# Multi-pass graph neural network: edge gathers, window sums, node updates

A Trainium2 kernel in raw Bass, and a series of changes to it. Each change is traced through the code, then its result is given.

Node features sit in `x` and edge sums in `acc`, both handled in chunks of 512 columns that rotate over four chains of SBUF and PSUM buffers (the fast path also uses side sets). In each of seven edge passes the Pool queue gathers table rows by `idx` into four `rows` slots, the vector engine builds one-hot masks over 112-node windows, TensorE contracts them into `ps_a`, and the vector engine adds the result to `acc`. After each pass a node step on TensorE, ScalarE and VectorE turns `acc` and `x` into the next table, which the sync queue stores to DRAM. Counting semaphores order the engines: `s_chunk` admits a chunk to its chain, `s_tab` and `s_stored` track the tables, `s_idx` the gathers, `s_agg` and `s_accdone` the sums. A runtime flag picks a fast path with one round per pass, or a path that loops over rounds and shifts the windows.

## The inputs

The reference program's inputs, by name, type and shape:

~~~text
x: float32 [12500, 64]
src: int32 [212500]
dst: int32 [212500]
edge_attr_16: float32 [212500, 16]
L0_gnn_W_in: float32 [64, 64]
L0_gnn_b_in: float32 [64]
L0_gnn_l1_W: float32 [128, 64]
L0_gnn_l1_b: float32 [64]
L0_gnn_l2_W: float32 [64, 1]
L0_gnn_l2_b: float32 [1]
L0_gnn_gcn_W: float32 [3, 64, 64]
L0_gnn_gcn_b: float32 [3, 64]
L2_gnn_W1: float32 [144, 64]
L2_gnn_b1: float32 [64]
L2_gnn_W2: float32 [64, 64]
L2_gnn_b2: float32 [64]
L2_gnn_Wu: float32 [128, 64]
L2_gnn_bu: float32 [64]
L3_gnn_W1: float32 [64, 64]
L3_gnn_b1: float32 [64]
L3_gnn_W2: float32 [64, 64]
L3_gnn_b2: float32 [64]
~~~

## The kernel

This version passes the check below. Parts that the changes do not touch are left out, as marked.

~~~python
from contextlib import ExitStack, nullcontext
import concourse.bass as bass
from concourse import mybir
P = 128
F = 64
F32 = mybir.dt.float32
BF16 = mybir.dt.bfloat16
I32 = mybir.dt.int32
ALU = mybir.AluOpType
ACT = mybir.ActivationFunctionType
AX_X = mybir.AxisListType.X
ds = bass.ds
DA = 16
WIN = P - DA
TG = 8
SLOTS = 4
CH = 512
EPS = 1e-5
CHAINS = 4
ROWS = 98
PHASE = 8
LAG = 3
FAR = 1.0e6
def sizes(n_nodes, n_edges):
    np_ = -(-(n_nodes + WIN) // CH) * CH
    ng = -(-n_edges // (P * TG * SLOTS)) * SLOTS
    return np_, ng, ng + SLOTS
def gnn_kernel(nc, t, out):
    N, E = t["n_nodes"], t["n_edges"]
    NP, NG, NGP = sizes(N, E)
    NCH = NP // CH
    NB = CH // P
    HI = NP // P
    ITERS = NG // SLOTS
    GE = TG * P
    assert NCH <= ITERS and NG % PHASE == 0 and PHASE == 2 * SLOTS
    BODIES = NG // PHASE
    BESIDE = BODIES - LAG
    assert 0 < BESIDE <= NCH <= BESIDE + LAG
    ctx = ExitStack()
    with ctx:
        def sb(name, shape, dt=F32):
            return ctx.enter_context(nc.sbuf_tensor(name, shape, dt))
        def ps(name, shape, dt=F32):
            return ctx.enter_context(nc.psum_tensor(name, shape, dt))
        def sem(name):
            return ctx.enter_context(nc.semaphore(name))
        def dram(name, shape):
            return nc.dram_tensor(name, shape, F32, kind="Internal").ap()
# ... lines 50 to 113 left out
        w2b = sb("w2b", [F + 2, F])
        wu = sb("wu", [F + 1, 2, F])
        w3 = sb("w3", [F, 2, F])
        bcol = sb("bcol", [F, 7])
        l2w = sb("l2w", [P, F])
        l2b = sb("l2b", [P, 1])
        l1b = sb("l1b", [P, F])
        b1 = sb("b1", [P, F])
        def halves(ring, slots):
            return [ring[:, n, h:h + TG // 2, :].rearrange("p a b -> p (a b)")
                    for n in range(slots) for h in (0, TG // 2)]
        spare = halves(hot, SLOTS) + halves(rows, SLOTS) + halves(whot, 2)
        assert len(spare) >= 4 * CHAINS and TG * P == 2 * CH
        T_ = [a[:, 0:NB * 3 * F].rearrange("p (b c) -> p b c", b=NB) for a in
              (hotT0[:, :, :].rearrange("p a b -> p (a b)"), spare_t[:, 0:GE], spare_t[:, GE:2 * GE],
               act_out[:, :, :, :].rearrange("p a b c -> p (a b c)"))]
        E_, S_, V_, L_ = ([spare[b * CHAINS + w][0:F, :] for w in range(CHAINS)] for b in range(4))
# ... lines 131 to 135 left out
        A_ = [ps_t[:, 0:512], ps_e[:, 0, :], ps_a[:, 0, :], ps_hx[:, 0, :]]
        B_ = [ps_t[:, 512:1024], ps_e[:, 1, :], ps_a[:, 1, :], ps_hx[:, 1, :]]
        BY_HOT, BY_ATTR, BY_WHOT = CHAINS, CHAINS + 1, CHAINS + 2
        hot_h, whot_h = halves(hot, 2), halves(whot, 2)
        for ring in (hot_h, [spare_t[:, 0:CH]] * 4, whot_h):
            for n, buf in enumerate((E_, S_, V_, L_)):
                buf.append(ring[n][0:F, :])
            T_.append(side_rows[:, :, :])
        A_ += [A_[0], ps_hx[:, 0, :], ps_hx[:, 0, :]]
        B_ += [B_[0], ps_hx[:, 1, :], ps_hx[:, 1, :]]
        def blocks(bank, width):
            return bank[:, 0:NB * width].rearrange("p (b c) -> p b c", b=NB)
        s_w = sem("weights_loaded")
        s_x = sem("x_loaded")
        s_e = sem("edges_loaded")
        s_cst = sem("consts_made")
        s_clear = sem("acc_and_x_rows_zeroed")
# ... lines 153 to 205 left out
        PASSES = (GATE, GCN1, GCN2, SUM, MLP, HOP1, HOP2)
        END = len(PASSES)
        DST_PASSES = (GATE, MLP)
        ROOTS, COUNT = GCN1, GCN2
        WEIGHTED = (GATE, GCN1, GCN2, SUM, HOP1, HOP2)
        MADE = {
# ... lines 212 to 218 left out
        def made(name, p, c):
            return c + (sum(NCH for q in MADE[name] if q < p) + 1)
        def side_chain(p):
            return {GATE: BY_ATTR, MLP: BY_WHOT}.get(p, BY_HOT)
# ... lines 223 to 233 left out
        def chains(eng, body, start=0, peel=False):
            def step(first, n, nth):
                turns = [body(first + w, w, nth) for w in range(n)]
                while turns:
                    turns = [g for g in turns if next(g, body) is not body]
            if start:
                assert NCH - start <= CHAINS
                return step(start, NCH - start, 0)
            if peel:
                step(0, CHAINS, 0)
            with eng.Fori(1 if peel else 0, NCH // CHAINS) as i:
                step(i * CHAINS, CHAINS, i)
            if NCH % CHAINS:
                step(NCH // CHAINS * CHAINS, NCH % CHAINS, NCH // CHAINS)
        def turns_of(w):
            return (NCH - w + CHAINS - 1) // CHAINS
        def stored_by(w, p, fast):
            if not fast:
                return 16 * turns_of(w) * (p + 1)
            return 16 * (turns_of(w) + p * (1 if w < NCH - BESIDE else 0))
        def stored_by2(w, p, fast):
            if p == GATE or not fast:
                return 16 * turns_of(w) * (DST_PASSES.index(p) + 1)
            return 16 * (turns_of(w) + (1 if w < NCH - BESIDE else 0))
        def side_by(p):
            return 16 * BESIDE * (p + (1 if p >= MLP else 0))
        def both(eng, regs, program):
            with eng.If(regs[1] == 1):
                program(True, 1)
            with eng.Else():
                program(False, regs[0])
        def each_round(eng, fast, R):
            return nullcontext(0) if fast else eng.Fori(0, R)
        def gathered(p, fast, i):
            return ((p * ITERS if fast else 0) + i + 1) * (16 * TG)
        def counts_at_zero(eng, fast, q):
            if not fast:
                wait_apart(eng, s_counted_back, q + 1)
        def counted(eng, fast, value):
            return value if fast else eng.snap(value)
        def wait_apart(eng, name, value):
            eng.wait_ge(name, value)
            eng.sem_inc(s_passed[eng.engine], 1)
        def cols(c):
            return ds(c * CH, CH)
        def blk(c, b):
            return ds(c * CH + b * P, P)
        @block.sync
        def _(sp):
            def bc(ap, n):
                return ap.rearrange("(a n) -> a n", a=1).broadcast_to([P, n])
            l = [(w_in[0:F, :], t["L0_gnn_W_in"]), (wcat[:, 0:F], t["L0_gnn_l1_W"][0:F, :]),
                 (wcat[:, F:2 * F], t["L0_gnn_gcn_W"][0, :, :]), (wcat[:, 2 * F:], t["L0_gnn_l1_W"][F:2 * F, :]),
                 (gcn_w[:, 0, :], t["L0_gnn_gcn_W"][1, :, :]), (gcn_w[:, 1, :], t["L0_gnn_gcn_W"][2, :, :]),
                 (w1a[:, 0:F], t["L2_gnn_W1"][0:F, :]), (w1a[:, F:], t["L2_gnn_W1"][F:2 * F, :]),
                 (win[WIN:P, 0, :], t["L2_gnn_W1"][2 * F:2 * F + DA, :]),
                 (win[WIN:P, 1, :], t["L2_gnn_W1"][2 * F:2 * F + DA, :]), (w2b[0:F, :], t["L2_gnn_W2"]),
                 (w2b[F:F + 1, :], t["L2_gnn_b2"].rearrange("(a n) -> a n", a=1)),
                 (wu[0:F, 0, :], t["L2_gnn_Wu"][0:F, :]), (wu[0:F, 1, :], t["L2_gnn_Wu"][F:2 * F, :]),
                 (w3[:, 0, :], t["L3_gnn_W1"]), (w3[:, 1, :], t["L3_gnn_W2"]),
                 (bcol[:, :], t["bias_cols"]),
                 (l2w[:, :], bc(t["L0_gnn_l2_W"].rearrange("a b -> (a b)"), F)), (l2b[:, :], bc(t["L0_gnn_l2_b"], 1)),
                 (l1b[:, :], bc(t["L0_gnn_l1_b"], F)), (b1[:, :], bc(t["L2_gnn_b1"], F))]
            sp.dma_start(x[0:F, :], t["xT"]).then_inc(s_x, 16)
            sp.dma_start(src[:, :], t["src_cols"]).then_inc(s_e, 16)
            sp.dma_start(dloc[:, :].bitcast(I32), t["dst_cols"]).then_inc(s_e, 16)
            sp.dma_start(rows[0:NG // 2, 0:2, :, :].rearrange("p a b c -> p (a b c)").bitcast(I32),
                         t["dst_groups"]).then_inc(s_e, 16)
            sp.wait_ge(s_cst, 3)
            for o, i in l:
                sp.dma_start(o, i).then_inc(s_w, 16)
            assert len(l) + 1 == n_w
            sp.wait_ge(s_prep, 1)
            sp.dma_start(span_dram[0, :].rearrange("(p k) -> p k", k=2), low[:, :]).then_inc(s_span_out, 16)
            sp.dma_start(span_dram[1, :].rearrange("(p k) -> p k", k=2), high[:, :]).then_inc(s_span_out, 16)
            sp.wait_ge(s_span_out, 32)
            sp.dma_start(base0[:, :], bc(span_dram[0, :], NG)).then_inc(s_span_in, 16)
            sp.dma_start(span[:, :], bc(span_dram[1, :], NG)).then_inc(s_span_in, 16)
            def body(c, w, nth, p):
                table = tab_gate if p == GATE else out if p == END else tab[p]
                width = 2 * F if p == GATE else F
                done, done2 = (s_stored[w], s_stored2[w]) if w < CHAINS else (s_side, s_side)
                sp.wait_ge(s_tab, made(s_tab, p, c))
                sp.dma_start(table[ds(c * CH, CH), :].rearrange("(b p) f -> p b f", p=P),
                             T_[w][:, :, 0:width]).then_inc(done, 16)
                if p in DST_PASSES:
                    sp.dma_start(tab_dst[DST_PASSES.index(p)][ds(c * CH, CH), :].rearrange("(b p) f -> p b f", p=P),
                                 T_[w][:, :, width:width + F]).then_inc(done2, 16)
                yield
            chains(sp, lambda c, w, nth: body(c, w, nth, GATE))
            sp.wait_ge(s_rounds, 1)
            regs = [sp.value_load(rounds[0:1, n:n + 1], min_val=1 - n, max_val=(N // WIN + 2, 1)[n]) for n in range(2)]
            def program(fast, R):
                for p in PASSES[1:] + (END,):
                    if fast:
                        with sp.Fori(0, BESIDE) as c:
                            next(body(c, side_chain(p - 1), c, p))
                    chains(sp, lambda c, w, nth, p=p: body(c, w, nth, p), start=BESIDE if fast else 0)
                for w in range(CHAINS):
                    sp.wait_ge(s_stored[w], stored_by(w, END, fast))
                if fast:
                    sp.wait_ge(s_side, side_by(END))
            both(sp, regs, program)
        @block.gpsimd
        def _(pool):
# ... lines 339 to 343 left out
            pool.wait_ge(s_cst, 3)
            nc.gpsimd.iota(iota_i[:, :], [[1, P]], base=0, channel_multiplier=0).then_inc(s_cst, 1)
            pool.wait_ge(s_cst, 4)
            nc.gpsimd.iota(eidx[:, :], [[P, TG]], base=(NG - SLOTS) * GE, channel_multiplier=1).then_inc(s_cst, 1)
            pool.wait_ge(s_cst, 5)
            nc.gpsimd.iota(two_i[:, :], [[0, 1]], base=-F, channel_multiplier=1).then_inc(s_cst, 1)
            pool.wait_ge(s_cst, 6)
            nc.gpsimd.iota(reach_i.rearrange("p (a b) -> p a b", b=PHASE), [[CH, BODIES], [0, PHASE]], base=-(LAG - 1) * CH, channel_multiplier=0)\
# ... lines 352 to 369 left out
                                    compare_op=ALU.not_equal, fill=1.0, base=-F,
                                    pattern=[[0, F]], channel_multiplier=1).then_inc(s_cst, 1)
            pool.wait_ge(s_cst, 14)
            nc.gpsimd.memset(x[F:P, :], 0.0).then_inc(s_clear, 1)
            pool.wait_ge(s_clear, 1)
            nc.gpsimd.memset(acc[:, :], 0.0).then_inc(s_clear, 1)
            pool.wait_ge(s_clear, 2)
            def gathers(p, fast, R):
                table = tab_gate if p == GATE else tab[p]
                width = 2 * F if p == GATE else F
                with each_round(pool, fast, R) as r:
                    q = counted(pool, fast, r + R * p)
                    with pool.Fori(0, ITERS) as i:
                        for u in range(SLOTS):
                            wait_apart(pool, s_idx, q * (NG + SLOTS) + i * SLOTS + (u + 1))
                            for j in range(TG):
                                nc.gpsimd.indirect_dma_start(
                                    rows[:, u, j, 0:width], None, table,
                                    bass.IndirectOffsetOnAxis(idx[:, u, j:j + 1], 0)).then_inc(s_gather[u], 16)
                    if not fast:
                        wait_apart(pool, s_agg, (q + 1) * (NG + 1))
                        for u in range(SLOTS):
                            pool.wait_ge(s_gather[u], ITERS * 16 * TG)
                        pool.inc_swdge_sem(s_gather, [ITERS * 16 * TG] * SLOTS, mode="sub")
                        pool.sem_inc(s_counted_back, 1)
            pool.wait_ge(s_rounds, 1)
            regs = [pool.value_load(rounds[0:1, n:n + 1], min_val=1 - n, max_val=(N // WIN + 2, 1)[n]) for n in range(2)]
            def program(fast, R):
                if not fast:
                    pool.sem_inc(s_counted_back, 1)
                for p in PASSES:
                    for w in range(CHAINS):
                        pool.wait_ge(s_stored[w], stored_by(w, p, fast))
                    if fast and p > 0:
                        pool.wait_ge(s_side, side_by(p))
                    gathers(p, fast, R)
            both(pool, regs, program)
        @block.tensor
        def _(pe):
# ... lines 409 to 411 left out
            pe.wait_ge(s_x, 16)
            pe.wait_ge(s_clear, 1)
            def transposes(i, u, kq):
                pe.wait_ge(s_hot, kq * (NG + 1) + (i * SLOTS + u + 1))
                for j in range(TG):
                    last = nc.tensor.transpose(ps_t[0:WIN, j * P:(j + 1) * P], hot[:, u % SLOTS, j, 0:WIN], ident[:, :])
                last.then_inc(s_tp, 1)
# ... lines 419 to 429 left out
            def add_edges(u, lhs, rhs, m=0, rows=F):
                for j in range(TG):
                    last = mm(ps_a[m:m + rows, u % 2, 0:WIN], lhs(j), rhs(j), start=j == 0, stop=j == TG - 1)
                return last
            def message_sums(u, count):
                pe.wait_ge(s_relu, count)
                add_edges(u, lambda j: act_out[:, u % 2, j, :], lambda j: hot[:, u, j, 0:WIN]).then_inc(s_agg, 1)
            def sums(p, i, u, r, fast, nth_w):
# ... lines 438 to 443 left out
                if p == GATE:
                    last = add_edges(u, lambda j: onesm[:, u % 2, j, :], lambda j: hot[:, u, j, 0:WIN], F, 2)
                last.then_inc(s_agg, 1)
                if p == COUNT:
                    pe.wait_ge(s_lohi, r * NG + k + 1)
                    for j in range(TG):
                        last = mm(ps_h[:, 0:HI], lo_hot[:, j, :], hi_hot[:, j, :], start=j == 0, stop=j == TG - 1)
                    last.then_inc(s_hist, 1)
            def to_table(w, c, p, s_in, inb, weights, width):
                wait_apart(pe, s_in, made(s_in, p, c))
                for b in range(NB):
                    last = mm(blocks(B_[w], width)[:, b, :], inb[:, b * P:(b + 1) * P], weights, start=True, stop=True)
                return last
            def norm(w, c, p, cmat):
                wait_apart(pe, s_xin, made(s_xin, p, c))
                mm(A_[w][0:F, :], cmat, L_[w], start=True, stop=True).then_inc(s_xc, 1)
                yield
                wait_apart(pe, s_sq, made(s_sq, p, c))
                mm(B_[w][0:F, :], mean[:, :], S_[w], start=True, stop=True).then_inc(s_var, 1)
                yield
            def spread(w, c, which):
                mm(B_[w][0:F, :], rowsel[:, which, :], acc[0:ROWS, cols(c)], start=True, stop=True).then_inc(s_row, 1)
            def back(w, c, p):
                wait_apart(pe, s_tab, made(s_tab, p, c))
                for b in range(NB):
                    last = mm(A_[w][0:F, b * P:(b + 1) * P], T_[w][:, b, 0:F], ident[:, :], start=True, stop=True)
                last.then_inc(s_back, 1)
            def node(c, w, nth, p):
                eye = ident[0:F, 0:F]
                if p in (MLP, HOP1, HOP2, END):
                    if w >= CHAINS:
                        wait_apart(pe, s_final, c + ((p - 1) * BESIDE + 1))
                    else:
                        wait_apart(pe, s_chunk, made(s_chunk, p, c))
                if p == GATE:
                    wait_apart(pe, s_chunk, made(s_chunk, p, c))
                    mm(A_[w][0:F, :], w_in[:, :], x[0:F + 1, cols(c)], start=True, stop=True).then_inc(s_mm, 1)
                    yield
                    to_table(w, c, p, s_emb, E_[w], wcat[:, 0:2 * F], 2 * F)
                    for b in range(NB):
                        last = mm(blocks(A_[w], F)[:, b, :], E_[w][:, b * P:(b + 1) * P], wcat[:, 2 * F:],
                                  start=True, stop=True)
                    last.then_inc(s_tabps, 1)
                    yield
                elif p in (GCN1, GCN2):
                    yield
                    to_table(w, c, p, s_emb, E_[w], gcn_w[:, p - 1, :], F).then_inc(s_tabps, 1)
                    for _ in range(7):
                        yield
                elif p == SUM:
                    yield
                    yield from norm(w, c, p, center4[:, :])
                    wait_apart(pe, s_std, made(s_std, p, c))
                    spread(w, c, 0)
                    yield
                    yield
                    to_table(w, c, p, s_y, E_[w], eye, F).then_inc(s_tabps, 1)
                    for _ in range(3):
                        yield
                elif p == MLP:
# ... lines 504 to 507 left out
                    yield
                    to_table(w, c, p, s_y, E_[w], w1a[:, :], 2 * F).then_inc(s_tabps, 1)
                    for _ in range(3):
                        yield
                elif p == HOP1:
                    mm(A_[w][0:F, :], w2b[:, :], acc[0:F + 2, cols(c)], start=True, stop=True).then_inc(s_mm, 1)
                    mm(B_[w][0:F, :], rowsel_x[:, :], x[0:F + 1, cols(c)], start=True, stop=True).then_inc(s_row, 1)
                    yield
                    yield
                    wait_apart(pe, s_agg0, made(s_agg0, p, c))
                    mm(A_[w][0:F, :], wu[:, 0, :], x[0:F + 1, cols(c)], start=True, stop=False)
                    mm(A_[w][0:F, :], wu[0:F, 1, :], E_[w], start=False, stop=True).then_inc(s_mm2, 1)
                    yield
                    yield from norm(w, c, p, center[:, :])
                    to_table(w, c, p, s_y, E_[w], eye, F).then_inc(s_tabps, 1)
                    yield
                    back(w, c, p)
# ... lines 525 to 540 left out
                else:
# ... lines 542 to 548 left out
                    yield
                    to_table(w, c, p, s_y, E_[w], eye, F).then_inc(s_tabps, 1)
                    yield
                    yield
            chains(pe, lambda c, w, nth: node(c, w, nth, GATE))
            pe.wait_ge(s_prep, 2)
            pe.wait_ge(s_rounds, 1)
            regs = [pe.value_load(rounds[0:1, n:n + 1], min_val=1 - n, max_val=(N // WIN + 2, 1)[n]) for n in range(2)]
            def program(fast, R):
                for p in PASSES:
                    with each_round(pe, fast, R) as r:
                        counts_at_zero(pe, fast, counted(pe, fast, r + R * p))
                        kq = counted(pe, fast, r + R * DST_PASSES.index(p) if p in DST_PASSES else 0)
                        nth_w = counted(pe, fast, r + R * WEIGHTED.index(p) if p in WEIGHTED else 0)
                        if p in DST_PASSES:
                            transposes(0, 0, kq)
                            expand(p, 0, 0, r, kq)
                        def group(i, u):
                            if p in DST_PASSES:
                                transposes(i, u + 1, kq)
                            if p == MLP:
                                message_sums((u - 1) % SLOTS, r * (NG + 1) + (i * SLOTS + u + 1))
                            if p in DST_PASSES:
                                expand(p, i, u + 1, r, kq)
                            if p != MLP:
                                sums(p, i, u, r, fast, nth_w)
                        if fast:
                            beside(pe, p, group, node)
                        else:
                            with pe.Fori(0, ITERS) as i:
                                for u in range(SLOTS):
                                    group(i, u)
                        if p == MLP:
                            message_sums(SLOTS - 1, (r + 1) * (NG + 1))
                    pe.wait_ge(s_accdone, p + 1)
                    chains(pe, lambda c, w, nth, p=p: node(c, w, nth, p + 1), start=BESIDE if fast else 0)
            both(pe, regs, program)
        @block.scalar
        def _(act):
            A = nc.scalar.activation
            act.wait_ge(s_w, 16 * (n_w - 1))
            R = None
            def load_dst(p, b_load, u, n_expr):
                act.dma_start(win[0:WIN, u % 2, :], tab_dst[DST_PASSES.index(p)][ds(b_load, WIN), :]).then_inc(s_win[u % 2], 16)
                if p == MLP:
                    act.dma_start(hotT[u % 2][WIN:P, :, :].rearrange("p a b -> p (a b)"),
                                  t["attrT"][:, ds(n_expr * GE, GE)]).then_inc(s_attr[u % 2], 16)
            def copy_transposed(u):
                A(hotT[u % 2][0:WIN, :, :].rearrange("p a b -> p (a b)"), ps_t[0:WIN, :], ACT.Copy).then_inc(s_tc, 1)
            def norm(w, c, p):
                act.wait_ge(s_xc, made(s_xc, p, c))
                A(S_[w], A_[w][0:F, :], ACT.Square).then_inc(s_sq, 1)
                yield
                act.wait_ge(s_var, made(s_var, p, c))
                A(V_[w], B_[w][0:F, :], ACT.Sqrt, bias=eps_col[:, :]).then_inc(s_std, 1)
                yield
            def node(c, w, nth, p):
                if p in (GCN1, GCN2):
                    if w >= CHAINS:
                        wait_apart(act, s_final, c + ((p - 1) * BESIDE + 1))
                    else:
                        wait_apart(act, s_chunk, made(s_chunk, p, c))
                if p in (GATE, HOP1):
                    yield
                if p == GATE:
                    act.wait_ge(s_mm, made(s_mm, p, c))
                    A(E_[w], A_[w][0:F, :], ACT.Identity, bias=bcol[:, 0:1]).then_inc(s_emb, 1)
                    yield
                elif p in (GCN1, GCN2):
                    A(E_[w], acc[0:F, cols(c)], ACT.Relu, bias=bcol[:, p:p + 1]).then_inc(s_emb, 1)
                    for _ in range(8):
                        yield
                elif p == HOP1:
                    yield
                    act.wait_ge(s_mm2, made(s_mm2, p, c))
                    A(S_[w], A_[w][0:F, :], ACT.Relu, bias=bcol[:, 4:5]).then_inc(s_h, 1)
                    yield
                    yield from norm(w, c, p)
                    for _ in range(3):
                        yield
                elif p == SUM:
                    yield
                    yield from norm(w, c, p)
                    for _ in range(5):
                        yield
                elif p == MLP:
                    yield
                    yield
                    yield from norm(w, c, p)
                    for _ in range(4):
                        yield
                elif p == END:
                    for _ in range(3):
                        yield
                    yield from norm(w, c, p)
                    for _ in range(3):
                        yield
# ... lines 646 to 648 left out
            def root(nth, c):
                act.wait_ge(s_deg, nth + 1)
                A(x[96:98, cols(c)], acc[96:98, cols(c)], ACT.Sqrt).then_inc(s_root, 1)
# ... lines 652 to 668 left out
                            def group(i, u):
                                k = i * SLOTS + u
                                b = act.value_load(base_i[0:1, ds(i * SLOTS + (u + 3), 1)], min_val=0, max_val=N)
                                act.wait_ge(s_ex, kq * (NG + 1) + k + 1)
                                load_dst(p, b, u, i * SLOTS + (u + 2))
                                act.wait_ge(s_tp, kq * (NG + 1) + k + 2)
                                copy_transposed(u + 1)
                                if p == GATE:
                                    act.wait_ge(s_logit, kq * NG + k + 1)
                                    A(sig[:, u % 2, :], logit[:, u % 2, :], ACT.Sigmoid, bias=l2b[:, 0:1]).then_inc(s_sig, 1)
                                else:
                                    act.wait_ge(s_pre, r * NG + k + 1)
                                    A(act_out[:, u % 2, :, :], pre[:, :, :], ACT.Relu).then_inc(s_relu, 1)
# ... lines 682 to 711 left out
                        chains(act, lambda c, w, nth, p=p: node(c, w, nth, p + 1), start=BESIDE if fast else 0)
            both(act, regs, program)
        @block.vector
        def _(dve):
            V = nc.vector
            V.memset(token[:, :], 0.0).then_inc(s_chunk, CHAINS)
            dve.wait_ge(s_e, 48)
            g2 = rows[0:NG // 2, 0:2, :, :].rearrange("p a b c -> p a (b c)").bitcast(I32)
            V.tensor_reduce(low[:, :], g2, AX_X, ALU.min)
            V.tensor_reduce(high[:, :], g2, AX_X, ALU.max).then_inc(s_prep, 1)
            V.tensor_copy(dst[:, :], dloc[:, :].bitcast(I32))
            V.tensor_copy(gate[:, :], src[:, :])
            dve.drain()
            V.tensor_tensor(notself[:, :], gate[:, :], dst[:, :], ALU.not_equal)
            dve.drain()
            V.memset(gate[:, :], 0.0)
            dve.wait_ge(s_cst, 14)
            V.tensor_copy(iota[:, :], iota_i[:, :])
            V.tensor_copy(plus[:, :], two_i[:, :])
            V.memset(eps_col[:, :], EPS)
            for g in range(NG - SLOTS, NG):
                c0 = g * TG
                dve.drain()
# ... lines 735 to 737 left out
                dve.drain()
                V.tensor_tensor(notself[:, c0:c0 + TG], notself[:, c0:c0 + TG], pad_ok[:, :], ALU.mult)
                V.tensor_tensor(dst[:, c0:c0 + TG], dst[:, c0:c0 + TG], pad_far[:, :], ALU.add)
            V.memset(dst[:, NG * TG:NGP * TG], -FAR)
            V.tensor_tensor(center[:, :], ident[0:F, 0:F], mean[:, :], ALU.subtract)
            dve.drain()
            V.tensor_scalar(center4[:, :], center[:, :], 0.25, None, ALU.mult).then_inc(s_prep, 1)
            V.memset(onesm[:, :, :, :], 1.0)
            V.memset(base[:, :], 0.0)
            V.memset(zeros[:, :], 0.0)
            dve.drain()
            dve.wait_ge(s_span_in, 32)
            V.tensor_tensor(span[:, :], span[:, :], base0[:, :], ALU.subtract)
            dve.drain()
            V.tensor_reduce(spanm[:, :], span[:, :], AX_X, ALU.max)
            dve.drain()
            V.tensor_copy(span[:, :], reach_i[:, :])
# ... lines 755 to 764 left out
            V.tensor_copy(rounds[:, 1:2], slack[:, :])
            V.tensor_copy(rounds[:, 0:1], spanm[:, :]).then_inc(s_rounds, 1)
            dve.wait_ge(s_w, 16 * (n_w - 1))
            dve.wait_ge(s_x, 16)
            dve.wait_ge(s_rounds, 1)
            regs = [dve.value_load(rounds[0:1, n:n + 1], min_val=1 - n, max_val=(N // WIN + 2, 1)[n]) for n in range(2)]
            def set_idx(k_expr, slot):
                V.tensor_copy(idx[:, slot, :], src[:, ds(k_expr, TG)]).then_inc(s_idx, 1)
            def norm_end(w, c, p, o):
                dve.wait_ge(s_std, made(s_std, p, c))
                V.reciprocal(L_[w], V_[w])
                yield
                dve.drain()
                return V.tensor_tensor(o, A_[w][0:F, :], L_[w], ALU.mult)
            def free_rows(w, c, p, nth, fast):
                dve.wait_ge(s_tabps, made(s_tabps, p, c))
                if p == GATE:
                    if type(nth) is not int or nth > 0:
                        wait_apart(dve, s_stored[w], nth * 16)
                        wait_apart(dve, s_stored2[w], nth * 16)
                elif w < CHAINS:
                    wait_apart(dve, s_stored[w], nth * 16 + stored_by(w, p - 1, fast))
                    if p in DST_PASSES:
                        wait_apart(dve, s_stored2[w], nth * 16 + stored_by2(w, GATE, fast))
            def final(w, c, p):
                if w >= CHAINS:
                    dve.drain()
                    V.memset(token[:, CHAINS:CHAINS + 1], 0.0).then_inc(s_final, 1)
            def finish(w, c, p):
                dve.drain()
                if w >= CHAINS:
                    dve.wait_ge(s_side, side_by_chunk(p, c))
                V.memset(token[:, w:w + 1], 0.0).then_inc(s_chunk, 1)
            def side_by_chunk(p, c):
                per = 32 if p == MLP else 16
                return c * per + (side_by(p - 1) + per)
            def each_node(v, width):
                return v.rearrange("p (a f) -> p a f", a=1).broadcast_to([P, NB, width])
            def clear(c):
                V.tensor_copy(acc[0:F, cols(c)], zeros[:, :])
            def node(c, w, nth, p, fast=False):
                xc, ac = x[0:F, cols(c)], acc[0:F, cols(c)]
                A, B = A_[w][0:F, :], B_[w][0:F, :]
                final(w, c, p)
                if p == GATE:
                    free_rows(w, c, p, nth, fast)
                    V.tensor_copy(T_[w][:, :, 0:2 * F], blocks(B_[w], 2 * F))
                    V.tensor_tensor(T_[w][:, :, 2 * F:], blocks(A_[w], F), each_node(l1b[:, :], F), ALU.add).then_inc(s_tab, 1)
                    V.scalar_tensor_tensor(xc, xc, 4.0, E_[w], ALU.mult, ALU.add)
                    finish(w, c, p)
                    yield
                elif p in (GCN1, GCN2):
                    yield
                    yield
                    free_rows(w, c, p, nth, fast)
                    V.tensor_copy(T_[w][:, :, 0:F], blocks(B_[w], F)).then_inc(s_tab, 1)
                    V.tensor_tensor(xc, xc, E_[w], ALU.add)
                    clear(c)
# ... lines 823 to 826 left out
                elif p == SUM:
                    V.scalar_tensor_tensor(L_[w], ac, bcol[:, 3:4], xc, ALU.add, ALU.add).then_inc(s_xin, 1)
                    yield
                    yield
# ... lines 831 to 833 left out
                    dve.drain()
                    dve.wait_ge(s_row, made(s_row, p, c))
                    V.tensor_tensor(E_[w], xc, B, ALU.mult).then_inc(s_y, 1)
                    clear(c)
                    yield
                    free_rows(w, c, p, nth, fast)
                    V.tensor_copy(T_[w][:, :, 0:F], blocks(B_[w], F)).then_inc(s_tab, 1)
                    yield
                    finish(w, c, p)
                    yield
                elif p == MLP:
                    yield
                    dve.wait_ge(s_row, made(s_row, p, c))
                    V.tensor_tensor(S_[w], ac, B, ALU.mult)
                    dve.drain()
                    V.tensor_tensor(L_[w], S_[w], xc, ALU.add).then_inc(s_xin, 1)
                    clear(c)
                    yield
                    yield
                    yield
                    (yield from norm_end(w, c, p, E_[w])).then_inc(s_y, 1)
                    dve.drain()
                    V.tensor_copy(xc, E_[w])
# ... lines 857 to 890 left out
                else:
# ... lines 892 to 894 left out
                    yield
                    dve.wait_ge(s_mm, made(s_mm, p, c))
                    V.tensor_scalar(S_[w], A, bcol[:, 6:7], None, ALU.add)
                    dve.drain()
                    V.scalar_tensor_tensor(V_[w], S_[w], 0.01, S_[w], ALU.mult, ALU.max)
                    dve.drain()
                    V.tensor_tensor(L_[w], V_[w], xc, ALU.add).then_inc(s_xin, 1)
                    yield
                    yield
                    yield
                    (yield from norm_end(w, c, p, E_[w])).then_inc(s_y, 1)
                    yield
                    free_rows(w, c, p, nth, fast)
                    V.tensor_copy(T_[w][:, :, 0:F], blocks(B_[w], F)).then_inc(s_tab, 1)
                    finish(w, c, p)
                    yield
                if p in (HOP1, HOP2):
# ... lines 912 to 914 left out
                    V.tensor_tensor(T_[w][:, :, 0:F], blocks(B_[w], F),
                                    inv_out[:, ds(c * NB, NB)].rearrange("p (b a) -> p b a", a=1).broadcast_to([P, NB, F]),
                                    ALU.mult).then_inc(s_tab, 1)
                    if p == HOP2:
                        yield
                    yield
                    wait_apart(dve, s_back, made(s_back, p, c))
                    V.tensor_copy(ac, A)
                    finish(w, c, p)
                    yield
            def onehot(o, k, weight=None):
                for j in range(TG):
                    if weight is None:
                        last = V.tensor_scalar(o[:, j, 0:WIN], iota[:, 0:WIN], dloc[:, ds(k * TG + j, 1)], None, ALU.is_equal)
                    else:
                        last = V.tensor_scalar(o[:, j, 0:WIN], iota[:, 0:WIN], dloc[:, ds(k * TG + j, 1)],
                                               weight[:, ds(k * TG + j, 1)], ALU.is_equal, ALU.mult)
                return last
            def start_round(p, fast, r, q):
                dve.drain()
                V.tensor_tensor(dloc[:, :].rearrange("p (g t) -> p g t", t=TG),
                                dst[:, :].rearrange("p (g t) -> p g t", t=TG),
                                base[:, 1:1 + NGP].rearrange("p (g a) -> p g a", a=1).broadcast_to([P, NGP, TG]),
                                ALU.subtract)
                dve.drain()
                V.tensor_copy(base_i[:, :], base[:, :]).then_inc(s_base, 1)
                if p == COUNT:
                    V.memset(hist[:, :], 0.0)
                if p == MLP:
                    wait_apart(dve, s_stored[CHAINS - 1], stored_by(CHAINS - 1, p, fast))
                    wait_apart(dve, s_stored2[CHAINS - 1], stored_by2(CHAINS - 1, p, fast))
                    V.memset(hot[:, SLOTS - 1, :, :], 0.0)
                    V.memset(act_out[:, 1, :, :], 0.0).then_inc(s_relu, 1)
                else:
                    V.memset(ps_a[:, 1, 0:WIN], 0.0).then_inc(s_agg, 1)
                for u in range(SLOTS - 1):
                    set_idx(u * TG, u)
                if p in DST_PASSES:
                    onehot(hot[:, 0, :, :], 0).then_inc(s_hot, 1)
                wait_apart(dve, s_base, q + 1)
            def end_round(p, q, g_rows):
                b = dve.value_load(base_i[0:1, NG:NG + 1], min_val=0, max_val=N)
                dve.drain()
                dve.wait_ge(s_agg, (q + 1) * (NG + 1))
                V.tensor_tensor(acc[0:g_rows, ds(b, WIN)], acc[0:g_rows, ds(b, WIN)],
                                ps_a[0:g_rows, (SLOTS - 1) % 2, 0:WIN], ALU.add)
                V.tensor_copy(idx[:, SLOTS - 1, :], src[:, 0:TG]).then_inc(s_idx, 1)
                dve.drain()
                V.tensor_scalar(base[:, 1:1 + NG], base[:, 1:1 + NG], float(WIN), float(N), ALU.add, ALU.min)
            def roots(c, nth):
                sl = cols(c)
                V.tensor_scalar(acc[96:98, sl], acc[64:66, sl], plus[64:66, :], 1.0, ALU.add, ALU.max).then_inc(s_deg, 1)
                V.tensor_scalar(x[64:65, sl], acc[64:65, sl], 1e-6, None, ALU.add)
                yield
                dve.drain()
                V.reciprocal(x[64:65, sl], x[64:65, sl])
                yield
                dve.wait_ge(s_root, nth + 1)
                V.reciprocal(acc[96:98, sl], x[96:98, sl])
                dve.drain()
                V.tensor_scalar(x[96:98, sl], acc[64:66, sl], plus[64:66, :], 1.0, ALU.add, ALU.min)
                yield
                dve.drain()
                V.tensor_tensor(acc[96:98, sl], acc[96:98, sl], x[96:98, sl], ALU.mult)
                yield
            def edge_pass(p, fast, R):
                if p == COUNT:
                    for w in range(CHAINS):
                        dve.wait_ge(s_stored[w], stored_by(w, p, fast))
                g_rows = F + 2 if p == GATE else F
                dve.drain()
                V.tensor_copy(base[:, 1:1 + NG], base0[:, :])
                with each_round(dve, fast, R) as r:
                    q = counted(dve, fast, r + R * p)
                    kq = counted(dve, fast, r + R * DST_PASSES.index(p)) if p in DST_PASSES else 0
                    start_round(p, fast, r, q)
                    counts_at_zero(dve, fast, q)
                    def group(i, u):
                        k = i * SLOTS + u
                        b = dve.value_load(base_i[0:1, ds(k, 1)], min_val=0, max_val=N)
                        if p in DST_PASSES:
# ... lines 996 to 1002 left out
                            if p == MLP:
                                last.then_inc(s_pre, 1)
                            else:
                                dve.drain()
# ... lines 1007 to 1009 left out
                                dve.drain()
                                V.tensor_reduce(logit[:, u % 2, :], pre[:, :, :], AX_X, ALU.add).then_inc(s_logit, 1)
                        dve.drain()
                        dve.wait_ge(s_agg, q * (NG + 1) + k + 1)
# ... lines 1014 to 1076 left out
                                for u in range(SLOTS):
                                    group(i, u)
                    else:
                        with dve.Fori(0, ITERS) as i:
                            for u in range(SLOTS):
                                group(i, u)
                    end_round(p, q, g_rows)
                if p == COUNT:
                    dve.drain()
                    V.tensor_scalar(hist[:, :], hist[:, :], 1.0, None, ALU.add)
                V.memset(inwin[:, 0:1], 0.0).then_inc(s_accdone, 1)
            chains(dve, lambda c, w, nth: node(c, w, nth, GATE), peel=True)
            dve.wait_ge(s_clear, 2)
            def program(fast, R):
                for p in PASSES:
                    edge_pass(p, fast, R)
                    if p == SUM:
                        dve.wait_ge(s_outroot, 1)
                        V.reciprocal(inv_out[:, :], hist[:, :])
                    dve.drain()
                    chains(dve, lambda c, w, nth, p=p: node(c, w, nth, p + 1, fast), start=BESIDE if fast else 0)
            both(dve, regs, program)
_W = ["L0_gnn_W_in", "L0_gnn_l1_W", "L0_gnn_l1_b", "L0_gnn_l2_W", "L0_gnn_l2_b", "L0_gnn_gcn_W",
      "L2_gnn_W1", "L2_gnn_b1", "L2_gnn_W2", "L2_gnn_b2", "L2_gnn_Wu", "L3_gnn_W1", "L3_gnn_W2"]
def kernel(**inputs):
# ... lines 1102 to 1108 left out
    def cols(v, m, mode):
        return np.ascontiguousarray(np.pad(v, (0, m * per - e), mode=mode).reshape(-1, P).T)
# ... lines 1111 to 1123 left out
    t = {k: nc.dram_tensor(f"in_{k}", v.shape, mybir.dt.from_np(v.dtype), kind="ExternalInput").ap()
         for k, v in arrays.items()}
    t["n_nodes"], t["n_edges"] = n, e
    out = nc.dram_tensor("out_0", (np_, F), F32, kind="ExternalOutput").ap()
# ... lines 1128 to 1131 left out
~~~

## The check

Each version is built for the chip and then run in the instruction-level simulator with its race detector on. The run must end, and the outputs must be finite and agree with the reference within bounds. A version can fail by a data race (a PSUM bank conflict among them), a semaphore race, a deadlock, NaN or inf, wrong values, a read of memory that it has not written, or a refusal by the build. The simulator fills memory that was never written with NaN and refuses most reads of bytes that still belong to an earlier tile.

## Change 1, to the kernel above

~~~diff
--- before.py
+++ after.py
@@ -768,6 +768,7 @@
             dve.wait_ge(s_x, 16)
             dve.wait_ge(s_rounds, 1)
             regs = [dve.value_load(rounds[0:1, n:n + 1], min_val=1 - n, max_val=(N // WIN + 2, 1)[n]) for n in range(2)]
+            V.memset(token[:, :], 0.0).then_inc(s_chunk, CHAINS)
             def set_idx(k_expr, slot):
                 V.tensor_copy(idx[:, slot, :], src[:, ds(k_expr, TG)]).then_inc(s_idx, 1)
             def norm_end(w, c, p, o):
@@ -778,11 +779,7 @@
                 return V.tensor_tensor(o, A_[w][0:F, :], L_[w], ALU.mult)
             def free_rows(w, c, p, nth, fast):
                 dve.wait_ge(s_tabps, made(s_tabps, p, c))
-                if p == GATE:
-                    if type(nth) is not int or nth > 0:
-                        wait_apart(dve, s_stored[w], nth * 16)
-                        wait_apart(dve, s_stored2[w], nth * 16)
-                elif w < CHAINS:
+                if p > 0 and w < CHAINS:
                     wait_apart(dve, s_stored[w], nth * 16 + stored_by(w, p - 1, fast))
                     if p in DST_PASSES:
                         wait_apart(dve, s_stored2[w], nth * 16 + stored_by2(w, GATE, fast))
@@ -811,7 +808,12 @@
                     V.tensor_copy(T_[w][:, :, 0:2 * F], blocks(B_[w], 2 * F))
                     V.tensor_tensor(T_[w][:, :, 2 * F:], blocks(A_[w], F), each_node(l1b[:, :], F), ALU.add).then_inc(s_tab, 1)
                     V.scalar_tensor_tensor(xc, xc, 4.0, E_[w], ALU.mult, ALU.add)
-                    finish(w, c, p)
+                    yield
+                    if w == 0:
+                        dve.drain()
+                    dve.wait_ge(s_stored[w], nth * 16 + 16)
+                    dve.wait_ge(s_stored2[w], nth * 16 + 16)
+                    V.memset(token[:, w:w + 1], 0.0).then_inc(s_chunk, 1)
                     yield
                 elif p in (GCN1, GCN2):
                     yield
@@ -1085,8 +1087,7 @@
                     dve.drain()
                     V.tensor_scalar(hist[:, :], hist[:, :], 1.0, None, ALU.add)
                 V.memset(inwin[:, 0:1], 0.0).then_inc(s_accdone, 1)
-            chains(dve, lambda c, w, nth: node(c, w, nth, GATE), peel=True)
-            dve.wait_ge(s_clear, 2)
+            chains(dve, lambda c, w, nth: node(c, w, nth, GATE))
             def program(fast, R):
                 for p in PASSES:
                     edge_pass(p, fast, R)
~~~

The change adds a second `token` memset raising `s_chunk` by `CHAINS`, reworks how the GATE branch waits for stores and frees its chunk, and drops `peel=True` and the vector engine's wait on `s_clear`. Two things are to be checked: whether `s_chunk` admits a chunk only once its chain's buffers are free, and whether the first accumulation into `acc` is ordered after its zeroing.

The first full `token` memset raises `s_chunk` to 4, and the added one, issued ahead of the GATE chains, raises it to 8. TensorE's GATE step waits for `made(s_chunk, p, c)`, which is c + 1. Chunk 4, the second turn of chain 0, needs 5, so it is admitted with no chunk freed. Its first matmul writes `A_[w][0:F, :]`, and `A_[0]` is `ps_t[:, 0:512]`, one 2 KiB bank. For chunk 0 the vector engine reads that bank through `blocks(A_[w], F)`. The read raises `s_tab`, which TensorE's GATE step does not wait for; `s_chunk` is raised for it by a later `token` memset, behind two store waits. The matmul's own wait has already passed, so TensorE can write the bank while VectorE reads it. The Trainium skill's PSUM page says that such a meeting raises a collision error and is not arbitrated.

Adds into `acc` begin in `program`, after the GATE chains. `pool.wait_ge(s_clear, 2)` still precedes every gather, and off the fast path `counts_at_zero` waits for a count raised behind it. The bank in `ps_t` is met earlier.

Verdict: it fails with a data race.

Result: the version failed with a data race.

~~~text
PsumBankConflict: PSUM bank conflict (core 0): PE WRITE(ps_t) and the earlier DVE READ(ps_t) both use PSUM bank 0, partitions 0-31, and nothing orders them: the earlier instruction is DVE instruction #45 and engine PE is only synchronized with DVE instructions through #43. Two engines may not access one 2048-byte PSUM bank within the same 32-partition quadrant at the same time, reads included and whether or not their bytes overlap (here partitions 0-127 on DVE and 0-63 on PE): the bank is one single-ported RAM per partition and the hardware does not arbitrate. On trn2 the NEFF runs to completion and NRT reports TRAINIUM_NC_ERROR_TYPE_PSUM_COLLISION (NRT_EXEC_COMPLETED_WITH_ERR, code 1004), a colliding read can return corrupted data and a colliding Activation or DVE write is mostly dropped; measured for every pairing of a PE write, an Activation read or write and a DVE read or write in one block, clean across quadrants and across banks. Order the two with a semaphore wait, or put them on different banks. (neuron-cc's scheduler fences such pairs, in a pass concourse does not run; Tile serializes the accesses to each PSUM bank.)
[cut]
~~~

## Change 2, to the kernel above

~~~diff
--- before.py
+++ after.py
@@ -373,7 +373,6 @@
             nc.gpsimd.memset(x[F:P, :], 0.0).then_inc(s_clear, 1)
             pool.wait_ge(s_clear, 1)
             nc.gpsimd.memset(acc[:, :], 0.0).then_inc(s_clear, 1)
-            pool.wait_ge(s_clear, 2)
             def gathers(p, fast, R):
                 table = tab_gate if p == GATE else tab[p]
                 width = 2 * F if p == GATE else F
~~~

The change removes the Pool queue's wait for `s_clear` to reach 2, which followed its memset of `acc`. Two things are to be checked: whether every other engine's first access to `acc` is ordered after that memset by some remaining wait, and whether nothing the Pool queue issues afterwards, the gathers into `rows` included, depends on that memset having finished.

Pool's memset of `x[F:P, :]` gives `s_clear` its first increment and the memset of `acc` its second, so count 2 means that `acc` is zeroed. The vector engine's GATE branch writes `T_`, `xc` and `token` and does not touch `acc`. Behind those chains stands `dve.wait_ge(s_clear, 2)`, and `program`, with its adds into `acc`, follows it. TensorE's chains after a pass wait for `s_accdone`, raised at the end of `edge_pass`; its node steps that the fast path runs beside the edges read `acc` behind `s_final` or `s_xin`, which the vector engine raises inside `program`. ScalarE reads sums that the vector engine has added, under waits this change leaves alone. Every access stays behind count 2.

After the memset, Pool waits for `s_rounds`, loads `rounds`, off the fast path raises `s_counted_back`, and gathers. A gather reads `idx` and a DRAM table and writes `rows`; none of these is `acc`. Each gather also waits for `s_idx` of at least 1, which the vector engine raises inside `program`, behind its own `dve.wait_ge(s_clear, 2)`. Pool therefore reaches its first gather with `acc` already zeroed.

Verdict: it passes the check.

Result: the version passed the check.

## Change 3, to the kernel above

This one passes the check and is taken as given; a later change starts from it.

~~~diff
--- before.py
+++ after.py
@@ -117,7 +117,7 @@
         bcol = sb("bcol", [F, 7])
         l2w = sb("l2w", [P, F])
         l2b = sb("l2b", [P, 1])
-        l1b = sb("l1b", [P, F])
+        l1b = sb("l1b", [P, 3 * F])
         b1 = sb("b1", [P, F])
         def halves(ring, slots):
             return [ring[:, n, h:h + TG // 2, :].rearrange("p a b -> p (a b)")
@@ -143,6 +143,8 @@
             T_.append(side_rows[:, :, :])
         A_ += [A_[0], ps_hx[:, 0, :], ps_hx[:, 0, :]]
         B_ += [B_[0], ps_hx[:, 1, :], ps_hx[:, 1, :]]
+        def pair(w, h):
+            return (B_, A_)[h][w][:, 0:6 * F].rearrange("p (b c) -> p b c", b=2)
         def blocks(bank, width):
             return bank[:, 0:NB * width].rearrange("p (b c) -> p b c", b=NB)
         s_w = sem("weights_loaded")
@@ -293,12 +295,8 @@
                  (w3[:, 0, :], t["L3_gnn_W1"]), (w3[:, 1, :], t["L3_gnn_W2"]),
                  (bcol[:, :], t["bias_cols"]),
                  (l2w[:, :], bc(t["L0_gnn_l2_W"].rearrange("a b -> (a b)"), F)), (l2b[:, :], bc(t["L0_gnn_l2_b"], 1)),
-                 (l1b[:, :], bc(t["L0_gnn_l1_b"], F)), (b1[:, :], bc(t["L2_gnn_b1"], F))]
+                 (l1b[:, 2 * F:], bc(t["L0_gnn_l1_b"], F)), (b1[:, :], bc(t["L2_gnn_b1"], F))]
             sp.dma_start(x[0:F, :], t["xT"]).then_inc(s_x, 16)
-            sp.dma_start(src[:, :], t["src_cols"]).then_inc(s_e, 16)
-            sp.dma_start(dloc[:, :].bitcast(I32), t["dst_cols"]).then_inc(s_e, 16)
-            sp.dma_start(rows[0:NG // 2, 0:2, :, :].rearrange("p a b c -> p (a b c)").bitcast(I32),
-                         t["dst_groups"]).then_inc(s_e, 16)
             sp.wait_ge(s_cst, 3)
             for o, i in l:
                 sp.dma_start(o, i).then_inc(s_w, 16)
@@ -479,10 +477,9 @@
                     wait_apart(pe, s_chunk, made(s_chunk, p, c))
                     mm(A_[w][0:F, :], w_in[:, :], x[0:F + 1, cols(c)], start=True, stop=True).then_inc(s_mm, 1)
                     yield
-                    to_table(w, c, p, s_emb, E_[w], wcat[:, 0:2 * F], 2 * F)
+                    wait_apart(pe, s_emb, made(s_emb, p, c))
                     for b in range(NB):
-                        last = mm(blocks(A_[w], F)[:, b, :], E_[w][:, b * P:(b + 1) * P], wcat[:, 2 * F:],
-                                  start=True, stop=True)
+                        last = mm(pair(w, b // 2)[:, b % 2, :], E_[w][:, b * P:(b + 1) * P], wcat[:, :], start=True, stop=True)
                     last.then_inc(s_tabps, 1)
                     yield
                 elif p in (GCN1, GCN2):
@@ -586,6 +583,10 @@
         @block.scalar
         def _(act):
             A = nc.scalar.activation
+            act.dma_start(rows[0:NG // 2, 0:2, :, :].rearrange("p a b c -> p (a b c)").bitcast(I32),
+                          t["dst_groups"]).then_inc(s_e, 16)
+            act.dma_start(src[:, :], t["src_cols"]).then_inc(s_e, 16)
+            act.dma_start(dloc[:, :].bitcast(I32), t["dst_cols"]).then_inc(s_e, 16)
             act.wait_ge(s_w, 16 * (n_w - 1))
             R = None
             def load_dst(p, b_load, u, n_expr):
@@ -715,6 +716,7 @@
         def _(dve):
             V = nc.vector
             V.memset(token[:, :], 0.0).then_inc(s_chunk, CHAINS)
+            V.memset(l1b[:, 0:2 * F], 0.0)
             dve.wait_ge(s_e, 48)
             g2 = rows[0:NG // 2, 0:2, :, :].rearrange("p a b c -> p a (b c)").bitcast(I32)
             V.tensor_reduce(low[:, :], g2, AX_X, ALU.min)
@@ -808,8 +810,10 @@
                 final(w, c, p)
                 if p == GATE:
                     free_rows(w, c, p, nth, fast)
-                    V.tensor_copy(T_[w][:, :, 0:2 * F], blocks(B_[w], 2 * F))
-                    V.tensor_tensor(T_[w][:, :, 2 * F:], blocks(A_[w], F), each_node(l1b[:, :], F), ALU.add).then_inc(s_tab, 1)
+                    for h in range(2):
+                        last = V.tensor_tensor(T_[w][:, 2 * h:2 * h + 2, :], pair(w, h),
+                                               l1b[:, :].rearrange("p (a f) -> p a f", a=1).broadcast_to([P, 2, 3 * F]), ALU.add)
+                    last.then_inc(s_tab, 1)
                     V.scalar_tensor_tensor(xc, xc, 4.0, E_[w], ALU.mult, ALU.add)
                     finish(w, c, p)
                     yield
@@ -931,6 +935,8 @@
                                                weight[:, ds(k * TG + j, 1)], ALU.is_equal, ALU.mult)
                 return last
             def start_round(p, fast, r, q):
+                for u in range(SLOTS - 1):
+                    set_idx(u * TG, u)
                 dve.drain()
                 V.tensor_tensor(dloc[:, :].rearrange("p (g t) -> p g t", t=TG),
                                 dst[:, :].rearrange("p (g t) -> p g t", t=TG),
@@ -947,8 +953,6 @@
                     V.memset(act_out[:, 1, :, :], 0.0).then_inc(s_relu, 1)
                 else:
                     V.memset(ps_a[:, 1, 0:WIN], 0.0).then_inc(s_agg, 1)
-                for u in range(SLOTS - 1):
-                    set_idx(u * TG, u)
                 if p in DST_PASSES:
                     onehot(hot[:, 0, :, :], 0).then_inc(s_hot, 1)
                 wait_apart(dve, s_base, q + 1)
@@ -1085,8 +1089,7 @@
                     dve.drain()
                     V.tensor_scalar(hist[:, :], hist[:, :], 1.0, None, ALU.add)
                 V.memset(inwin[:, 0:1], 0.0).then_inc(s_accdone, 1)
-            chains(dve, lambda c, w, nth: node(c, w, nth, GATE), peel=True)
-            dve.wait_ge(s_clear, 2)
+            chains(dve, lambda c, w, nth: node(c, w, nth, GATE))
             def program(fast, R):
                 for p in PASSES:
                     edge_pass(p, fast, R)
~~~

## Change 4, on top of change 3

~~~diff
--- before.py
+++ after.py
@@ -956,15 +956,16 @@
                 if p in DST_PASSES:
                     onehot(hot[:, 0, :, :], 0).then_inc(s_hot, 1)
                 wait_apart(dve, s_base, q + 1)
-            def end_round(p, q, g_rows):
+            def end_round(p, fast, q, g_rows):
                 b = dve.value_load(base_i[0:1, NG:NG + 1], min_val=0, max_val=N)
                 dve.drain()
                 dve.wait_ge(s_agg, (q + 1) * (NG + 1))
                 V.tensor_tensor(acc[0:g_rows, ds(b, WIN)], acc[0:g_rows, ds(b, WIN)],
                                 ps_a[0:g_rows, (SLOTS - 1) % 2, 0:WIN], ALU.add)
                 V.tensor_copy(idx[:, SLOTS - 1, :], src[:, 0:TG]).then_inc(s_idx, 1)
-                dve.drain()
-                V.tensor_scalar(base[:, 1:1 + NG], base[:, 1:1 + NG], float(WIN), float(N), ALU.add, ALU.min)
+                if not fast:
+                    dve.drain()
+                    V.tensor_scalar(base[:, 1:1 + NG], base[:, 1:1 + NG], float(WIN), float(N), ALU.add, ALU.min)
             def roots(c, nth):
                 sl = cols(c)
                 V.tensor_scalar(acc[96:98, sl], acc[64:66, sl], plus[64:66, :], 1.0, ALU.add, ALU.max).then_inc(s_deg, 1)
@@ -986,8 +987,6 @@
                     for w in range(CHAINS):
                         dve.wait_ge(s_stored[w], stored_by(w, p, fast))
                 g_rows = F + 2 if p == GATE else F
-                dve.drain()
-                V.tensor_copy(base[:, 1:1 + NG], base0[:, :])
                 with each_round(dve, fast, R) as r:
                     q = counted(dve, fast, r + R * p)
                     kq = counted(dve, fast, r + R * DST_PASSES.index(p)) if p in DST_PASSES else 0
@@ -1084,12 +1083,17 @@
                         with dve.Fori(0, ITERS) as i:
                             for u in range(SLOTS):
                                 group(i, u)
-                    end_round(p, q, g_rows)
+                    end_round(p, fast, q, g_rows)
+                if not fast:
+                    dve.drain()
+                    V.tensor_copy(base[:, 1:1 + NG], base0[:, :])
                 if p == COUNT:
                     dve.drain()
                     V.tensor_scalar(hist[:, :], hist[:, :], 1.0, None, ALU.add)
                 V.memset(inwin[:, 0:1], 0.0).then_inc(s_accdone, 1)
-            chains(dve, lambda c, w, nth: node(c, w, nth, GATE))
+            chains(dve, lambda c, w, nth: node(c, w, nth, GATE), peel=True)
+            V.tensor_copy(base[:, 1:1 + NG], base0[:, :])
+            dve.wait_ge(s_clear, 2)
             def program(fast, R):
                 for p in PASSES:
                     edge_pass(p, fast, R)
~~~

The change copies `base0` into `base` once after the GATE chains and at each non-fast pass end, makes the `end_round` advance non-fast only, and restores `peel=True` and the `s_clear` wait. Two things are to be checked: whether `base` holds the right window starts at every `start_round` on both paths, and whether `s_accdone` still implies the last `acc` addition has landed.

On the fast path `each_round` gives one round, and in the version it starts from the advance in `end_round` was overwritten when the next `edge_pass` copied `base0`. That advance now sits under `if not fast`, and the copy after the GATE chains leaves `base[:, 1:1 + NG]` equal to `base0` for all seven passes. Off the fast path each round still adds `WIN`, 112, capped at N, and after the last round a drain and a copy restore `base0`. `start_round` drains before the subtraction that reads `base`, so the copy or advance has landed.

The last add of a pass is the `V.tensor_tensor` into `acc` in `end_round`. Behind it come the copy into `idx[:, SLOTS - 1, :]` and the `inwin` memset that raises `s_accdone`. The Trainium skill's PSUM page calls the VectorE queue strict FIFO, with increments firing on completion. The `inwin` memset stands behind the add in that queue, so `s_accdone` still means a finished `acc`.

Verdict: it passes the check.

Result: the version passed the check.

## Change 5, on top of change 4

~~~diff
--- before.py
+++ after.py
@@ -727,7 +727,7 @@
             V.tensor_tensor(notself[:, :], gate[:, :], dst[:, :], ALU.not_equal)
             dve.drain()
             V.memset(gate[:, :], 0.0)
-            dve.wait_ge(s_cst, 14)
+            dve.wait_ge(s_cst, 12)
             V.tensor_copy(iota[:, :], iota_i[:, :])
             V.tensor_copy(plus[:, :], two_i[:, :])
             V.memset(eps_col[:, :], EPS)
@@ -743,10 +743,12 @@
             V.memset(dst[:, NG * TG:NGP * TG], -FAR)
             V.tensor_tensor(center[:, :], ident[0:F, 0:F], mean[:, :], ALU.subtract)
             dve.drain()
-            V.tensor_scalar(center4[:, :], center[:, :], 0.25, None, ALU.mult).then_inc(s_prep, 1)
+            V.tensor_scalar(center4[:, :], center[:, :], 0.25, None, ALU.mult)
             V.memset(onesm[:, :, :, :], 1.0)
             V.memset(base[:, :], 0.0)
             V.memset(zeros[:, :], 0.0)
+            V.memset(acc[:, :], 0.0).then_inc(s_prep, 1)
+            V.memset(x[F:P, :], 0.0)
             dve.drain()
             dve.wait_ge(s_span_in, 32)
             V.tensor_tensor(span[:, :], span[:, :], base0[:, :], ALU.subtract)
@@ -770,6 +772,7 @@
             dve.wait_ge(s_x, 16)
             dve.wait_ge(s_rounds, 1)
             regs = [dve.value_load(rounds[0:1, n:n + 1], min_val=1 - n, max_val=(N // WIN + 2, 1)[n]) for n in range(2)]
+            V.memset(token[:, :], 0.0).then_inc(s_chunk, CHAINS)
             def set_idx(k_expr, slot):
                 V.tensor_copy(idx[:, slot, :], src[:, ds(k_expr, TG)]).then_inc(s_idx, 1)
             def norm_end(w, c, p, o):
~~~

The change lowers the vector engine's `s_cst` wait to 12, adds vector memsets of `acc` and `x[F:P, :]`, moves the second `s_prep` increment, and adds another `token` memset raising `s_chunk`. Two things are to be checked: whether the vector and Pool writes to `acc` and `x[F:P, :]` are ordered, and whether `s_chunk` counts only chunks whose chain buffers are free.

Pool's memset of `acc` waits for `s_clear` 1, raised by its memset of `x[F:P, :]`, and raises `s_clear` to 2. Both stand behind `pool.wait_ge(s_cst, 14)` and raise no `s_cst`, so no value of that count covers them. The vector engine issues `V.memset(acc[:, :], 0.0)` behind `dve.wait_ge(s_cst, 12)`, while `dve.wait_ge(s_clear, 2)` comes after the GATE chains. Two engines write all of `acc` with no order between them. `V.memset(x[F:P, :], 0.0)` has the same fault, one instruction later. Both sides store 0.0 and the adds follow count 2, so these writes alone would leave zeros on a chip; the race rule is what they break.

`s_chunk` receives 4 from each full `token` memset, 8 in all. GATE chunk 4 needs only 5, so TensorE may overwrite `A_[0]` while the vector engine still reads chunk 0 there. This second fault needs the later `token` memset, so the race on `acc` is met first.

Verdict: it fails with a data race.

Result: the version failed with a data race.

~~~text
RaceCondition: Single-core race (core 0)
WRITE(acc) without proper synchronization with prior op WRITE(acc) which is Pool instruction #21, but this WRITE is only synchronized with Pool instructions through #17.
Prior Instruction I-777 :  PL Memset wait:S[acc_and_x_rows_zeroed]>=1 out=[dt.float32@acc_set:[[12800, 128], [1, 12800]]] mode=Const constant=0  update:S[acc_and_x_rows_zeroed]++1
Current Instruction I-10105 : DVE Memset out=[dt.float32@acc_set:[[12800, 128], [1, 12800]]] mode=Const constant=0  update:S[prep_done]++1
~~~

## Change 6, to the kernel above

~~~diff
--- before.py
+++ after.py
@@ -725,7 +725,7 @@
             V.tensor_tensor(notself[:, :], gate[:, :], dst[:, :], ALU.not_equal)
             dve.drain()
             V.memset(gate[:, :], 0.0)
-            dve.wait_ge(s_cst, 14)
+            dve.wait_ge(s_cst, 12)
             V.tensor_copy(iota[:, :], iota_i[:, :])
             V.tensor_copy(plus[:, :], two_i[:, :])
             V.memset(eps_col[:, :], EPS)
@@ -741,10 +741,12 @@
             V.memset(dst[:, NG * TG:NGP * TG], -FAR)
             V.tensor_tensor(center[:, :], ident[0:F, 0:F], mean[:, :], ALU.subtract)
             dve.drain()
-            V.tensor_scalar(center4[:, :], center[:, :], 0.25, None, ALU.mult).then_inc(s_prep, 1)
+            V.tensor_scalar(center4[:, :], center[:, :], 0.25, None, ALU.mult)
             V.memset(onesm[:, :, :, :], 1.0)
             V.memset(base[:, :], 0.0)
             V.memset(zeros[:, :], 0.0)
+            V.memset(acc[:, :], 0.0).then_inc(s_prep, 1)
+            V.memset(x[F:P, :], 0.0)
             dve.drain()
             dve.wait_ge(s_span_in, 32)
             V.tensor_tensor(span[:, :], span[:, :], base0[:, :], ALU.subtract)
~~~

The change lowers the vector engine's `s_cst` wait from 14 to 12, adds vector memsets of `acc` and `x[F:P, :]`, and moves the second `s_prep` increment onto the `acc` memset. Two things are to be checked: whether every Pool-made constant the vector engine reads is finished at count 12, and whether the vector and Pool memsets of `acc` and `x[F:P, :]` are ordered.

Pool raises `s_cst` one at a time. The `iota` into `iota_i` follows a wait for 3 and makes count 4; the one into `two_i` follows a wait for 5 and makes 6. The two vector copies directly under the lowered wait read these tensors, and 12 covers both.

Pool's memsets of `x[F:P, :]` and `acc` stand behind `pool.wait_ge(s_cst, 14)` and raise `s_clear` to 1 and then 2, so `s_cst` says nothing about them. The vector engine's `V.memset(acc[:, :], 0.0)` comes after `dve.wait_ge(s_cst, 12)`, and its `dve.wait_ge(s_clear, 2)` stands far later, after the GATE chains. When it writes `acc`, Pool's write of the whole of `acc` may be pending or under way, and neither waits for the other. `x[F:P, :]` is written twice in the same unordered way, one vector instruction later, so `acc` is met first. Both sides store 0.0 and the adds follow count 2, so a chip would still hold zeros; the two writes to `acc` are a race all the same.

Verdict: it fails with a data race.

Result: the version failed with a data race.

~~~text
RaceCondition: Single-core race (core 0)
WRITE(acc) without proper synchronization with prior op WRITE(acc) which is Pool instruction #21, but this WRITE is only synchronized with Pool instructions through #17.
Prior Instruction I-780 :  PL Memset wait:S[acc_and_x_rows_zeroed]>=1 out=[dt.float32@acc_set:[[12800, 128], [1, 12800]]] mode=Const constant=0  update:S[acc_and_x_rows_zeroed]++1
Current Instruction I-10124 : DVE Memset out=[dt.float32@acc_set:[[12800, 128], [1, 12800]]] mode=Const constant=0  update:S[prep_done]++1
~~~
